# A change to a kernel

A Trainium2 kernel in Tile. Each change is traced through the code before it is run; then its result is given, and at the end why.

## The inputs

From the reference program:

~~~python
kernel_name = 'mk_recurrent_d2_jaxref_r8_8e7c6c'
~~~

The reference program's inputs, by name, type and shape:

~~~text
L0_attn_x: float32 [1, 2048, 128]
L0_attn_Wq: float32 [128, 128]
L0_attn_bq: float32 [128]
L0_attn_Wk: float32 [128, 128]
L0_attn_bk: float32 [128]
L0_attn_Wv: float32 [128, 128]
L0_attn_bv: float32 [128]
L0_ffn_Wqkv: float32 [384, 128]
L0_ffn_bqkv: float32 [384]
L0_ffn_Wo: float32 [128, 128]
L0_ffn_bo: float32 [128]
L0_ffn_g1: float32 [128]
L0_ffn_be1: float32 [128]
L0_ffn_g2: float32 [128]
L0_ffn_be2: float32 [128]
L0_ffn_Wg: float32 [8, 128]
L0_ffn_W1: float32 [8, 128, 512]
L0_ffn_b1: float32 [8, 512]
L0_ffn_W2: float32 [8, 512, 128]
L0_ffn_b2: float32 [8, 128]
L1_attn_W_qkv: float32 [128, 384]
L1_attn_W_out: float32 [128, 128]
L1_ffn_g1: float32 [128]
L1_ffn_g2: float32 [128]
L1_ffn_Wq: float32 [128, 128]
L1_ffn_Wkc: float32 [32, 128]
L1_ffn_Wvc: float32 [32, 128]
L1_ffn_Wo: float32 [128, 128]
L1_ffn_Wr: float32 [8, 128]
L1_ffn_expert_bias: float32 [8]
L1_ffn_sW1: float32 [128, 128]
L1_ffn_sW2: float32 [128, 128]
L1_ffn_sW3: float32 [128, 128]
L1_ffn_eW1: float32 [8, 128, 128]
L1_ffn_eW2: float32 [8, 128, 128]
L1_ffn_eW3: float32 [8, 128, 128]
~~~

## The kernel

This version passes the check below.

~~~python
import math
from contextlib import ExitStack
import numpy as np
import concourse.bass as bass
import concourse.tile as tile
from concourse import mybir
from concourse.masks import make_identity
from concourse._compat import with_exitstack
F32 = mybir.dt.float32
F32R = mybir.dt.float32r
I32 = mybir.dt.int32
U8 = mybir.dt.uint8
AF = mybir.ActivationFunctionType
ALU = mybir.AluOpType
AX = mybir.AxisListType
PSUM = bass.MemoryType.PSUM
P = 128
T = 2048
NT = T // P
G = 4
NG = NT // G
GW = G * P
E = 8
FC = 4
H0 = 4
DK = P // H0
H1 = 16
HD = P // H1
CS = 64
NC = T // CS
GC = GW // CS
KR = 3 * DK + 2
NS = NT + E - 1
SLOTS = NS * P
WROW = 2 * FC * P + FC + P
NEG = -1.0e38
PACKS = {
    "gate0": [("wv", P), ("woT", P), ("wgT", E), ("bv", 1), ("g1", 1), ("be1", 1)],
    "attn0": [("wqT", P), ("wkT", P), ("wvT", P), ("bq", 1), ("bk", 1)],
    "layer1": [
        ("wqkv", 3 * P), ("wout", P), ("wqT", P), ("wkcT", 3 * DK), ("wvcT", DK), ("woT", P),
        ("wrT", E), ("eb", E), ("g1", 1), ("g2", 1),
    ],
}
ROWS = [("bo", P), ("g1", P), ("be1", P), ("g2", P), ("be2", P), ("bv", P)]
@with_exitstack
def two_layers(ctx: ExitStack, tc: tile.TileContext, a: dict, out: bass.AP):
    nc = tc.nc
    consts = ctx.enter_context(tc.tile_pool(name="consts", bufs=1))
    weights = ctx.enter_context(tc.tile_pool(name="weights", bufs=1))
    keep = ctx.enter_context(tc.tile_pool(name="keep", bufs=1))
    small = ctx.enter_context(tc.tile_pool(name="small", bufs=4))
    dram = ctx.enter_context(tc.tile_pool(name="dram", bufs=1, space=bass.MemoryType.DRAM))
    pss = ctx.enter_context(ExitStack())
    ps_s = pss.enter_context(tc.tile_pool(name="ps_s", bufs=2, space=PSUM))
    ps_t = pss.enter_context(tc.tile_pool(name="ps_t", bufs=2, space=PSUM))
    ps_o = pss.enter_context(tc.tile_pool(name="ps_o", bufs=2, space=PSUM))
    xs = keep.tile([P, NT, P], F32, tag="xs", name="xs")
    x_in = a["x"].rearrange("(n p) d -> p n d", p=P)
    def load_x(g):
        sl = slice(g * G, (g + 1) * G)
        nc.sync.dma_start(xs[:, sl, :], x_in[:, sl, :])
    l0s = ExitStack()
    l0 = l0s.enter_context(tc.tile_pool(name="l0", bufs=1))
    def pack(name, eng, pool):
        parts = PACKS[name]
        t = pool.tile([P, sum(w for _, w in parts)], F32, tag=name, name=name)
        eng.dma_start(t, a[name])
        lo = 0
        out = {}
        for part, w in parts:
            out[part] = t[:, lo : lo + w]
            lo += w
        return out
    load_x(0)
    wg0 = pack("gate0", nc.scalar, l0)
    load_x(1)
    rows_t = l0.tile([P, sum(w for _, w in ROWS)], F32, tag="rows", name="rows")
    nc.scalar.dma_start(rows_t, a["rows"].partition_broadcast(P))
    rows, lo = {}, 0
    for name, w in ROWS:
        rows[name] = rows_t[:, lo : lo + w]
        lo += w
    load_x(2)
    wa0 = pack("attn0", nc.scalar, l0)
    load_x(3)
    ident = consts.tile([P, P], F32, tag="ident", name="ident")
    make_identity(nc, ident)
    sorted_in = dram.tile([SLOTS, P], F32, tag="sorted_in", name="sorted_in")
    sorted_out = dram.tile([SLOTS, P], F32, tag="sorted_out", name="sorted_out")
    zero = consts.tile([P, P], F32, tag="zero", name="zero")
    nc.vector.memset(zero, 0.0)
    nc.sync.dma_start(
        sorted_in.rearrange("(n p) d -> p n d", p=P), zero.unsqueeze(1).to_broadcast([P, NS, P])
    )
    causal = consts.tile([P, P], F32, tag="causal", name="causal")
    nc.gpsimd.memset(causal, 0.0)
    nc.gpsimd.affine_select(
        out=causal, in_=causal, compare_op=ALU.is_ge, fill=NEG, base=0,
        pattern=[[-1, P]], channel_multiplier=1,
    )
    before_t = consts.tile([P, P], F32, tag="before_t", name="before_t")
    nc.gpsimd.memset(before_t, 1.0)
    nc.gpsimd.affine_select(
        out=before_t, in_=before_t, compare_op=ALU.is_gt, fill=0.0, base=0,
        pattern=[[1, P]], channel_multiplier=-1,
    )
    ones_t = consts.tile([P, P], F32, tag="ones_t", name="ones_t")
    nc.vector.memset(ones_t, 1.0)
    rev = consts.tile([P, E], F32, tag="rev", name="rev")
    for e in range(E):
        nc.gpsimd.memset(rev[:, e : e + 1], float(E - e))
    part_i = consts.tile([P, 1], I32, tag="part_i", name="part_i")
    part_f = consts.tile([P, 1], F32, tag="part_f", name="part_f")
    nc.gpsimd.iota(part_i, pattern=[[0, 1]], base=0, channel_multiplier=1)
    nc.vector.tensor_copy(part_f, part_i)
    first_i = consts.tile([P, NS], I32, tag="first_i", name="first_i")
    first_f = consts.tile([P, NS], F32, tag="first_f", name="first_f")
    nc.gpsimd.iota(first_i, pattern=[[P, NS]], base=0, channel_multiplier=0)
    nc.vector.tensor_copy(first_f, first_i)
    def evac(i, dst, src):
        if i % 2 == 0:
            nc.vector.tensor_copy(dst, src)
        else:
            nc.scalar.copy(dst, src)
    def moments(src, tiles, name):
        mv = small.tile([P, len(tiles), 2], F32, tag="mv", name=f"mv_{name}", bufs=6)
        for i, n in enumerate(tiles):
            st = small.tile([P, 6], F32, tag="st", name=f"st_{name}_{n}")
            nc.vector.bn_stats(st, src[:, n, :])
            nc.vector.bn_aggr(mv[:, i, :], st)
        return mv
    def rsqrt(v, eps, name):
        shape = [P, v.shape[1]]
        ve = small.tile(shape, F32, tag="rs_ve", name=f"ve_{name}")
        vh = small.tile(shape, F32, tag="rs_vh", name=f"vh_{name}")
        t = small.tile(shape, F32, tag="rs_t", name=f"t_{name}")
        r = small.tile(shape, F32, tag="rs_r", name=f"r_{name}", bufs=6)
        nc.vector.tensor_scalar(ve, v, eps, None, ALU.add)
        nc.vector.tensor_scalar(vh, ve, -0.5, None, ALU.mult)
        nc.vector.tensor_scalar(
            r.bitcast(I32), ve.bitcast(I32), -0.5, float(0x5F3759DF), ALU.mult, ALU.add
        )
        for _ in range(3):
            nc.vector.tensor_tensor(t, r, r, ALU.mult)
            nc.vector.tensor_tensor(t, t, vh, ALU.mult)
            nc.vector.scalar_tensor_tensor(r, t, 1.5, r, ALU.add, ALU.mult)
        return r
    def normalize(dst, src, g, eps, name):
        tiles = list(range(g * G, (g + 1) * G))
        mv = moments(src, tiles, f"{name}_{g}")
        r = rsqrt(mv[:, :, 1], eps, f"{name}_{g}")
        mr = small.tile([P, G], F32, tag="mr", name=f"mr_{name}_{g}", bufs=6)
        nc.vector.scalar_tensor_tensor(mr, mv[:, :, 0], -1.0, r, ALU.mult, ALU.mult)
        for i, n in enumerate(tiles):
            nc.gpsimd.tensor_scalar(
                dst[:, n, :], src[:, n, :], r[:, i : i + 1], mr[:, i : i + 1], ALU.mult, ALU.add
            )
        return mv, r
    def transpose_group(src, g, name):
        tp = ps_t.tile([P, GW], F32, tag="tp", name=f"tp_{name}_{g}")
        for j in range(G):
            nc.tensor.transpose(tp[:, j * P : (j + 1) * P], src[:, g * G + j, :], ident)
        return tp
    def project(w, rhs, name, m=P):
        ps = ps_o.tile([P, GW], F32, tag="po", name=name)
        nc.tensor.matmul(ps[:m, :], lhsT=w, rhs=rhs, start=True, stop=True)
        return ps
    def project_tokens(lhs, w, g, width, name):
        ps = ps_o.tile([P, GW], F32, tag="po", name=name)
        for j in range(G):
            n = g * G + j
            nc.tensor.matmul(
                ps[:, j * width : (j + 1) * width], lhsT=lhs[:, n * P : (n + 1) * P], rhs=w,
                start=True, stop=True,
            )
        return ps[:, : G * width].rearrange("p (j w) -> p j w", j=G)
    def spread(row, shape=(P, G, P)):
        return row.unsqueeze(1).to_broadcast(list(shape))
    def first_of_largest(v, pool, name, nt=NT):
        mx = pool.tile([P, nt], F32, tag=f"fl_mx{nt}", name=f"flm_{name}", bufs=2)
        oh = pool.tile([P, nt, E], F32, tag=f"fl_oh{nt}", name=f"flo_{name}", bufs=2)
        cm = pool.tile([P, nt], F32, tag=f"fl_cm{nt}", name=f"flc_{name}", bufs=2)
        whole = [P, nt, E]
        nc.vector.tensor_reduce(mx, v, AX.X, ALU.max)
        nc.vector.tensor_tensor(oh, v, mx.unsqueeze(2).to_broadcast(whole), ALU.is_equal)
        nc.vector.tensor_tensor(oh, oh, rev.unsqueeze(1).to_broadcast(whole), ALU.mult)
        nc.vector.tensor_reduce(cm, oh, AX.X, ALU.max)
        nc.vector.tensor_tensor(oh, oh, cm.unsqueeze(2).to_broadcast(whole), ALU.is_equal)
        return mx, oh
    def gate_stream(z, s, g):
        sl = slice(g * G, (g + 1) * G)
        th = l0.tile([P, G, P], F32, tag="th", name=f"th_{z.name}_{g}", bufs=2)
        nc.scalar.activation(th, z[:, sl, :], AF.Tanh, scale=0.5)
        nc.vector.scalar_tensor_tensor(th, th, 1.0, z[:, sl, :], ALU.add, ALU.mult)
        nc.vector.scalar_tensor_tensor(th, th, 0.5, s[:, sl, :], ALU.mult, ALU.mult)
        nc.vector.tensor_tensor(xs[:, sl, :], xs[:, sl, :], th, ALU.add)
    wf = l0.tile([P, P], F32, tag="wf", name="wf")
    bf_r = l0.tile([P, P], F32, tag="bf_r", name="bf_r")
    bv_b = l0.tile([P, P], F32, tag="bv_b", name="bv_b")
    ps = ps_o.tile([P, GW], F32, tag="po", name="wf_ps")
    nc.tensor.matmul(ps[:, :P], lhsT=wg0["wv"], rhs=wg0["woT"], start=True, stop=True)
    nc.vector.tensor_tensor(wf, ps[:, :P], ident, ALU.add)
    nc.vector.tensor_copy(bv_b, wg0["bv"].to_broadcast([P, P]))
    ps = ps_o.tile([P, GW], F32, tag="po", name="bf_ps")
    nc.tensor.matmul(ps[:, :P], lhsT=bv_b, rhs=wg0["woT"], start=True, stop=True)
    nc.vector.tensor_tensor(bf_r, ps[:, :P], rows["bo"], ALU.add)
    xn = l0.tile([P, NT, P], F32, tag="xn", name="xn0")
    xnT = l0.tile([P, T], F32, tag="xnT", name="xnT0")
    y = l0.tile([P, NT, P], F32, tag="y", name="y0")
    yT = l0.tile([P, T], F32, tag="yT", name="yT0")
    lg = l0.tile([P, NT, E], F32, tag="lg", name="lg0")
    qT = l0.tile([P, T], F32, tag="qT", name="qT0")
    kT = l0.tile([P, T], F32, tag="kT", name="kT0")
    val = l0.tile([P, NT, P + 1], F32, tag="val", name="val0")
    s0 = l0.tile([P, NT, P], F32, tag="s0", name="s0")
    nc.vector.memset(val[:, :, P : P + 1], 1.0)
    def f_x(g):
        normalize(xn, xs, g, 1e-5, "x0")
    def f_xt(g):
        cols = slice(g * GW, (g + 1) * GW)
        nc.scalar.copy(xnT[:, cols], transpose_group(xn, g, "xn0"))
        ps = project_tokens(xnT, wf, g, P, f"y0_{g}")
        nc.vector.tensor_tensor(y[:, g * G : (g + 1) * G, :], ps, spread(bf_r), ALU.add)
    def f_qkv(g):
        cols = slice(g * GW, (g + 1) * GW)
        ps = project(wa0["wqT"], xnT[:, cols], f"q0_{g}")
        nc.vector.tensor_scalar(
            qT[:, cols], ps, wa0["bq"], 1.0 / math.sqrt(P), ALU.add, ALU.mult
        )
        ps = project(wa0["wkT"], xnT[:, cols], f"k0_{g}")
        nc.scalar.activation(kT[:, cols], ps, AF.Identity, bias=wa0["bk"])
        ps = project_tokens(xnT, wa0["wvT"], g, P, f"v0_{g}")
        nc.scalar.copy(val[:, g * G : (g + 1) * G, 0:P], ps)
    def f_y(g):
        normalize(y, y, g, 1e-5, "y0")
    def f_yt(g):
        cols = slice(g * GW, (g + 1) * GW)
        tp = transpose_group(y, g, "y0")
        nc.scalar.activation(
            yT[:, cols], tp, AF.Identity, bias=wg0["be1"], scale=wg0["g1"]
        )
        ps = project_tokens(yT, wg0["wgT"], g, E, f"lg0_{g}")
        nc.vector.tensor_copy(lg[:, g * G : (g + 1) * G, :], ps)
    for s in range(NG + 3):
        for lag, f in ((3, f_yt), (2, f_y), (1, f_xt), (2, f_qkv), (0, f_x)):
            if 0 <= s - lag < NG:
                f(s - lag)
    _, sel = first_of_largest(lg, l0, "g0")
    sel2 = sel.rearrange("p n e -> p (n e)")
    ahead = ps_o.tile([P, GW], F32, tag="po", name="ahead")
    nc.tensor.matmul(ahead[:, :P], lhsT=before_t, rhs=sel2, start=True, stop=True)
    count = ps_o.tile([P, GW], F32, tag="po", name="count")
    nc.tensor.matmul(count[:, :P], lhsT=ones_t, rhs=sel.rearrange("p n e -> p e n"), start=True, stop=True)
    cum = l0.tile([P, E * NT + 1], F32, tag="cum", name="cum")
    nc.vector.memset(cum[:, 0:1], 0.0)
    nc.vector.tensor_tensor_scan(
        cum[:, 1:], ones_t, count[:, :P], 0.0, ALU.mult, ALU.add
    )
    lo_e = cum[:, 0 : E * NT].rearrange("p (e n) -> p e n", e=E)[:, :, 0]
    hi_e = cum[:, 1:].rearrange("p (e n) -> p e n", e=E)[:, :, NT - 1]
    room = small.tile([P, E], F32, tag="room", name="room")
    nc.vector.tensor_tensor(room, hi_e, lo_e, ALU.subtract)
    nc.vector.tensor_scalar(room, room, 1.0 / P, 127.0 / 256.0, ALU.mult, ALU.add)
    nc.vector.tensor_scalar(room, room, 8388608.0, None, ALU.add)
    nc.vector.tensor_scalar(room, room, 8388608.0, float(P), ALU.subtract, ALU.mult)
    ends = small.tile([P, E], F32, tag="ends", name="ends")
    nc.vector.tensor_tensor_scan(ends, ones_t[:, :E], room, 0.0, ALU.mult, ALU.add)
    shift = small.tile([P, E], F32, tag="shift", name="shift")
    nc.vector.tensor_tensor(shift, ends, room, ALU.subtract)
    nc.vector.tensor_tensor(shift, shift, lo_e, ALU.subtract)
    whole = [P, NT, E]
    place = l0.tile(whole, F32, tag="place", name="place")
    nc.vector.tensor_tensor(
        place, ahead[:, :P].rearrange("p (n e) -> p n e", e=E),
        cum[:, 0 : E * NT].rearrange("p (e n) -> p n e", e=E), ALU.add,
    )
    nc.vector.tensor_tensor(place, place, shift.unsqueeze(1).to_broadcast(whole), ALU.add)
    nc.vector.tensor_tensor(place, place, sel, ALU.mult)
    slot = l0.tile([P, NT], I32, tag="slot", name="slot")
    slot_f = small.tile([P, NT], F32, tag="slot_f", name="slot_f")
    nc.vector.tensor_reduce(slot_f, place, AX.X, ALU.add)
    nc.vector.tensor_copy(slot, slot_f)
    for n in range(NT):
        ins = nc.gpsimd.indirect_dma_start(
            out=sorted_in[:, :], out_offset=bass.IndirectOffsetOnAxis(ap=slot[:, n : n + 1], axis=0),
            in_=y[:, n, :], in_offset=None,
        )
        tc.declare_no_dep(ins.ins, group="scatter", reason="rows of their own")
        tc.add_to_no_dep_group("scatter", ins.ins)
    owner = l0.tile([P, NS, E], F32, tag="owner", name="owner")
    nc.vector.tensor_tensor(
        owner, ends.unsqueeze(1).to_broadcast([P, NS, E]),
        first_f.unsqueeze(2).to_broadcast([P, NS, E]), ALU.is_le,
    )
    owned = small.tile([P, NS], F32, tag="owned", name="owned")
    nc.vector.tensor_reduce(owned, owner, AX.X, ALU.add)
    nc.vector.tensor_scalar(owned, owned, float(E - 1), float(P), ALU.min, ALU.mult)
    wrow = l0.tile([P, NS], I32, tag="wrow", name="wrow")
    nc.vector.tensor_scalar(wrow, owned, part_f, None, ALU.add)
    def causal_scores(n):
        width = (n + 1) * P
        q = qT[:, n * P : (n + 1) * P]
        halves = [(lo, min(lo + 1024, width)) for lo in range(0, width, 1024)]
        mx = small.tile([P, 2], F32, tag="mx", name=f"mx{n}")
        pr = l0.tile([P, T], F32, tag="probs", name=f"probs{n}", bufs=2)
        held = []
        for i, (lo, hi) in enumerate(halves):
            s = ps_s.tile([P, 1024], F32, tag="s", name=f"s{n}_{i}")
            for c in range(lo, hi, 512):
                ce = min(c + 512, hi)
                nc.tensor.matmul(
                    s[:, c - lo : ce - lo], lhsT=q, rhs=kT[:, c:ce], start=True, stop=True
                )
            if hi == width:
                d = s[:, hi - lo - P : hi - lo]
                nc.vector.tensor_tensor(d, d, causal, ALU.add)
            nc.vector.tensor_reduce(
                mx[:, i : i + 1], s[:, : hi - lo], AX.X, ALU.max, negate=len(halves) == 1
            )
            held.append((lo, hi, s))
        neg = mx[:, 0:1]
        if len(halves) == 2:
            neg = small.tile([P, 1], F32, tag="neg", name=f"neg{n}")
            nc.vector.tensor_reduce(neg, mx, AX.X, ALU.max, negate=True)
        for lo, hi, s in held:
            nc.scalar.activation(pr[:, lo:hi], s[:, : hi - lo], AF.Exp, bias=neg)
        return pr
    def causal_close(n, pr):
        nk = n + 1
        po = ps_o.tile([P, GW], F32, tag="po", name=f"av{n}")
        blocks = [list(range(lo, min(lo + G, nk))) for lo in range(0, nk, G)]
        def turn(i):
            tp = ps_t.tile([P, GW], F32, tag="tp", name=f"pt{n}_{i}")
            for j, k in enumerate(blocks[i]):
                nc.tensor.transpose(
                    tp[:, j * P : (j + 1) * P], pr[:, k * P : (k + 1) * P], ident
                )
            pt = l0.tile([P, GW], F32, tag="pt", name=f"pts{n}_{i}", bufs=3)
            w = len(blocks[i]) * P
            evac(i, pt[:, :w], tp[:, :w])
            return pt
        turned = turn(0)
        for i, ks in enumerate(blocks):
            pt = turned
            if i + 1 < len(blocks):
                turned = turn(i + 1)
            yield
            for j, k in enumerate(ks):
                nc.tensor.matmul(
                    po[:, : P + 1], lhsT=pt[:, j * P : (j + 1) * P], rhs=val[:, k, :],
                    start=k == 0, stop=k == nk - 1,
                )
        rec = small.tile([P, 1], F32, tag="rec", name=f"rec{n}")
        nc.vector.reciprocal(rec, po[:, P : P + 1])
        nc.vector.scalar_tensor_tensor(
            s0[:, n, :], po[:, :P], rec, rows["bv"], ALU.mult, ALU.add
        )
    def causal_rows(tiles):
        before = None
        for n in tiles:
            pr = causal_scores(n)
            yield
            if before is not None:
                yield from causal_close(*before)
            before = (n, pr)
        yield from causal_close(*before)
    y2 = l0.tile([P, NT, P], F32, tag="y2", name="y2")
    wts, xts, hts, outs = {}, {}, {}, {}
    def expert_weights(t):
        w = l0.tile([P, WROW], F32, tag="wt", name=f"wt{t}", bufs=4)
        nc.gpsimd.indirect_dma_start(
            out=w, out_offset=None, in_=a["f0_experts"],
            in_offset=bass.IndirectOffsetOnAxis(ap=wrow[:, t : t + 1], axis=0),
        )
        wts[t] = w
    def expert_rows(t):
        k = min(G, NS - t)
        xr = l0.tile([P, G, P], F32, tag="xr", name=f"xr{t}", bufs=2)
        nc.sync.dma_start(
            xr[:, :k, :],
            sorted_in[t * P : (t + k) * P, :].rearrange("(n p) d -> p n d", p=P),
        )
        return xr, k
    def expert_turn(t, xr, k):
        tp = ps_t.tile([P, GW], F32, tag="tp", name=f"xt{t}")
        for j in range(k):
            nc.tensor.transpose(tp[:, j * P : (j + 1) * P], xr[:, j, :], ident)
        xt = l0.tile([P, GW], F32, tag="xt", name=f"xts{t}", bufs=2)
        nc.vector.tensor_scalar(
            xt[:, : k * P], tp[:, : k * P], wg0["g1"], wg0["be1"], ALU.mult, ALU.add
        )
        for j in range(k):
            xts[t + j] = xt[:, j * P : (j + 1) * P]
    def expert_first(t):
        w = wts[t]
        ps = ps_s.tile([P, 1024], F32, tag="s", name=f"eh{t}")
        ht = l0.tile([P, FC, P], F32, tag="ht", name=f"ht{t}", bufs=2)
        for f in range(FC):
            nc.tensor.matmul(
                ps[:, f * P : (f + 1) * P], lhsT=w[:, f * P : (f + 1) * P], rhs=xts[t],
                start=True, stop=True,
            )
        for f in range(FC):
            bias = w[:, 2 * FC * P + f : 2 * FC * P + f + 1]
            if f % 2 == 0:
                nc.scalar.activation(ht[:, f, :], ps[:, f * P : (f + 1) * P], AF.Relu, bias=bias)
            else:
                nc.vector.tensor_scalar(
                    ht[:, f, :], ps[:, f * P : (f + 1) * P], bias, 0.0, ALU.add, ALU.max
                )
        hts[t] = ht
    def expert_second(t):
        w, ht = wts.pop(t), hts.pop(t)
        ps = ps_o.tile([P, GW], F32, tag="po", name=f"eo{t}")
        for f in range(FC):
            nc.tensor.matmul(
                ps[:, :P], lhsT=ht[:, f, :], rhs=w[:, (FC + f) * P : (FC + f + 1) * P],
                start=f == 0, stop=f == FC - 1,
            )
        if t % G == 0:
            outs[t // G] = l0.tile([P, G, P], F32, tag="eo", name=f"eos{t}", bufs=2)
        o = outs[t // G]
        nc.vector.tensor_tensor(o[:, t % G, :], ps[:, :P], w[:, 2 * FC * P + FC :], ALU.add)
        if t % G == G - 1 or t == NS - 1:
            lo, k = t - t % G, t % G + 1
            nc.sync.dma_start(
                sorted_out[lo * P : (lo + k) * P, :].rearrange("(n p) d -> p n d", p=P),
                o[:, :k, :],
            )
    for t in range(3):
        expert_weights(t)
    rowsx = expert_rows(0)
    for _ in causal_rows(range(10)):
        pass
    for t in range(NS + 1):
        if t < NS:
            if t % G == 0:
                expert_turn(t, *rowsx)
                if t + G < NS:
                    rowsx = expert_rows(t + G)
            if t + 3 < NS:
                expert_weights(t + 3)
            expert_first(t)
        if t >= 1:
            expert_second(t - 1)
    moe = l0.tile([P, NT, P], F32, tag="xn", name="moe")
    for n in range(NT):
        nc.gpsimd.indirect_dma_start(
            out=moe[:, n, :], out_offset=None, in_=sorted_out[:, :],
            in_offset=bass.IndirectOffsetOnAxis(ap=slot[:, n : n + 1], axis=0),
        )
    for g in range(NG):
        sl = slice(g * G, (g + 1) * G)
        nc.vector.tensor_tensor(y2[:, sl, :], y[:, sl, :], spread(rows["g1"]), ALU.mult)
        nc.vector.tensor_tensor(y2[:, sl, :], y2[:, sl, :], spread(rows["be1"]), ALU.add)
    for _ in causal_rows(range(10, NT)):
        pass
    for g in range(NG):
        sl = slice(g * G, (g + 1) * G)
        nc.vector.tensor_tensor(moe[:, sl, :], moe[:, sl, :], y2[:, sl, :], ALU.add)
        normalize(moe, moe, g, 1e-5, "z0")
        nc.vector.tensor_tensor(moe[:, sl, :], moe[:, sl, :], spread(rows["g2"]), ALU.mult)
        nc.vector.tensor_tensor(moe[:, sl, :], moe[:, sl, :], spread(rows["be2"]), ALU.add)
        gate_stream(moe, s0, g)
    l0s.close()
    wl1 = pack("layer1", nc.sync, weights)
    wqkv1, wout1 = wl1["wqkv"], wl1["wout"]
    f1_wqT, f1_wkc, f1_wvcT, f1_woT = wl1["wqT"], wl1["wkcT"], wl1["wvcT"], wl1["woT"]
    f1_g1, f1_g2, f1_wrT = wl1["g1"], wl1["g2"], wl1["wrT"]
    pss.close()
    xn = keep.tile([P, NT, P], F32, tag="xn1", name="xn1")
    s1 = keep.tile([P, NT, P], F32, tag="s1", name="s1")
    comb = keep.tile([P, NT, E], F32, tag="comb", name="comb")
    nx2T = {}
    at = ExitStack()
    f1 = at.enter_context(tc.tile_pool(name="f1", bufs=1))
    a1 = at.enter_context(tc.tile_pool(name="a1", bufs=1))
    ps_pk = at.enter_context(tc.tile_pool(name="ps_pk", bufs=2, space=PSUM))
    ps_st = at.enter_context(tc.tile_pool(name="ps_st", bufs=2, space=PSUM))
    ps_av = at.enter_context(tc.tile_pool(name="ps_av", bufs=1, space=PSUM))
    ps_ck = at.enter_context(tc.tile_pool(name="ps_ck", bufs=2, space=PSUM))
    def bank(name, pool=None, tag="ck"):
        return (pool or ps_ck).tile([P, GW], F32, tag=tag, name=name)
    def flip(dst, src, tag, name, pool=None, scale=None, i=0):
        tp = bank(f"tp_{name}", pool, tag)
        for j in range(G):
            nc.tensor.transpose(tp[:, j * P : (j + 1) * P], src[:, j, :], ident)
        if scale is not None:
            nc.vector.tensor_scalar(dst, tp, scale, None, ALU.mult)
        else:
            evac(i, dst, tp)
    def onto_tokens(ps, lhs, w, width):
        for j in range(G):
            nc.tensor.matmul(
                ps[:, j * width : (j + 1) * width], lhsT=lhs[:, j * P : (j + 1) * P], rhs=w,
                start=True, stop=True,
            )
        return ps[:, : G * width].rearrange("p (j w) -> p j w", j=G)
    xnT = {}
    qs = f1.tile([KR, NG, H0, GW], F32R, tag="qs", name="qs")
    ks = f1.tile([KR, T], F32R, tag="ks", name="ks")
    nc.gpsimd.memset(ks[3 * DK :, :].bitcast(F32), 1.0)
    val = f1.tile([P, NT, DK], F32, tag="val", name="val2")
    ones = ones_t[:, :DK]
    scale = 1.0 / math.sqrt(DK)
    for g in range(NG):
        cols = slice(g * GW, (g + 1) * GW)
        tiles = slice(g * G, (g + 1) * G)
        mv, r = normalize(xn, xs, g, 1e-5, "x1")
        ms = small.tile([P, G], F32, tag="ms", name=f"ms_r1_{g}")
        nc.vector.tensor_tensor(ms, r, r, ALU.mult)
        nc.vector.tensor_tensor(ms, ms, mv[:, :, 1], ALU.mult)
        r = rsqrt(ms, 1e-6, f"r1_{g}")
        nx = f1.tile([P, G, P], F32, tag="nx", name=f"nx_{g}", bufs=2)
        for j in range(G):
            nc.gpsimd.tensor_scalar(
                nx[:, j, :], xn[:, g * G + j, :], r[:, j : j + 1], 0.0, ALU.mult, ALU.add
            )
        nxT = f1.tile([P, GW], F32, tag="nxT", name=f"nxT_{g}", bufs=2)
        flip(nxT, nx, "st", f"nx_{g}", ps_st, scale=f1_g1)
        xnT[g] = keep.tile([P, GW], F32, tag="xT", name=f"xnT1_{g}", bufs=NG + 1)
        flip(xnT[g], xn[:, tiles, :], "ck", f"xn1_{g}", i=1)
        ps = bank(f"q2_{g}", ps_pk, "pk")
        nc.tensor.matmul(ps, lhsT=f1_wqT, rhs=nxT, start=True, stop=True)
        qh = f1.tile([P, GW], F32R, tag="qh", name=f"qh_{g}", bufs=2)
        ql = f1.tile([P, GW], F32R, tag="ql", name=f"ql_{g}", bufs=2)
        nc.scalar.mul(qh, ps, scale)
        nc.vector.scalar_tensor_tensor(ql, ps, scale, qh.bitcast(F32), ALU.mult, ALU.subtract)
        for h in range(H0):
            part = slice(h * DK, (h + 1) * DK)
            for i, t in enumerate((qh, qh, ql)):
                nc.sync.dma_start(
                    qs[i * DK : (i + 1) * DK, g, h, :].bitcast(F32), t[part, :].bitcast(F32)
                )
        ps = bank(f"k2_{g}", ps_pk, "pk")
        nc.tensor.matmul(ps[: 3 * DK, :], lhsT=f1_wkc, rhs=nxT, start=True, stop=True)
        nc.scalar.copy(ks[: 3 * DK, cols], ps[: 3 * DK, :])
        low = slice(DK, 2 * DK)
        nc.vector.tensor_tensor(ks[low, cols], ps[low, :], ks[low, cols].bitcast(F32), ALU.subtract)
        nc.scalar.copy(val[:, tiles, :], onto_tokens(bank(f"v2_{g}"), nxT, f1_wvcT, DK))
    hmask = a1.tile([P, H1], F32, tag="hmask", name="hmask")
    sel1 = a1.tile([GC, GW], F32, tag="sel1", name="sel1")
    for m, pattern, cm, w in (
        (hmask, [[-HD, H1]], 1, HD),
        (sel1, [[1, GW]], -CS, CS),
    ):
        nc.gpsimd.memset(m, 1.0)
        nc.gpsimd.affine_select(
            out=m, in_=m, compare_op=ALU.is_ge, fill=0.0, base=0,
            pattern=pattern, channel_multiplier=cm,
        )
        nc.gpsimd.affine_select(
            out=m, in_=m, compare_op=ALU.is_ge, fill=0.0, base=w - 1,
            pattern=[[-pattern[0][0], pattern[0][1]]], channel_multiplier=-cm,
        )
    late_f = a1.tile([P, CS], F32, tag="late_f", name="late_f")
    late = a1.tile([P, CS], U8, tag="late", name="late")
    nc.gpsimd.memset(late_f, 1.0)
    for c in range(2):
        v = late_f[c * CS : (c + 1) * CS, :]
        nc.gpsimd.affine_select(
            out=v, in_=v, compare_op=ALU.is_gt, fill=0.0, base=0,
            pattern=[[1, CS]], channel_multiplier=-1,
        )
    nc.vector.tensor_copy(late, late_f)
    masked = a1.tile([P, 1], F32, tag="masked", name="masked")
    nc.gpsimd.memset(masked, -65000.0)
    vbs = []
    for b in range(2):
        vb = a1.tile([P, GC, H1 // 2, 2, HD + 1], F32, tag=f"vb{b}", name=f"vb{b}")
        nc.gpsimd.memset(vb, 0.0)
        for i in range(2):
            nc.gpsimd.memset(vb[i * CS : (i + 1) * CS, :, :, i, HD : HD + 1], 1.0)
        vbs.append(vb)
    cumk = a1.tile([P, NC + 1], F32, tag="cumk", name="cumk")
    cumv = a1.tile([P, NC + 1], F32, tag="cumv", name="cumv")
    nc.vector.memset(cumk[:, 0:1], 0.0)
    nc.vector.memset(cumv[:, 0:1], 0.0)
    whole = [P, H1 // 2, CS]
    def chunk_group(g):
        c0 = g * GC
        qT = a1.tile([P, GW], F32, tag="qT", name=f"qT1_{g}", bufs=2)
        kT = a1.tile([P, GW], F32, tag="kT", name=f"kT1_{g}", bufs=2)
        ps = bank(f"q1_{g}")
        nc.tensor.matmul(ps, lhsT=wqkv1[:, 0:P], rhs=xnT[g], start=True, stop=True)
        nc.scalar.mul(qT, ps, HD**-0.5)
        yield
        ps = bank(f"k1_{g}")
        nc.tensor.matmul(ps, lhsT=wqkv1[:, P : 2 * P], rhs=xnT[g], start=True, stop=True)
        nc.scalar.copy(kT, ps)
        m = small.tile([P, 2, GC], F32, tag="cm", name=f"cm{g}", bufs=2)
        nc.vector.tensor_reduce(m[:, 0, :], kT.rearrange("p (c k) -> p c k", k=CS), AX.X, ALU.add)
        yield
        ps = bank(f"v1_{g}")
        nc.tensor.matmul(ps, lhsT=wqkv1[:, 2 * P : 3 * P], rhs=xnT[g], start=True, stop=True)
        nc.vector.tensor_reduce(m[:, 1, :], ps.rearrange("p (c k) -> p c k", k=CS), AX.X, ALU.add)
        nc.vector.tensor_scalar(m, m, 1.0 / CS, None, ALU.mult)
        for i, cum in enumerate((cumk, cumv)):
            nc.vector.tensor_tensor_scan(
                cum[:, c0 + 1 : c0 + GC + 1], ones_t[:, :GC], m[:, i, :], cum[:, c0 : c0 + 1],
                ALU.mult, ALU.add,
            )
        ck = a1.tile([P, GC, H1], F32, tag="ckm", name=f"ckm{g}", bufs=2)
        nc.vector.tensor_tensor(
            ck, cumk[:, c0 : c0 + GC].unsqueeze(2).to_broadcast([P, GC, H1]),
            hmask.unsqueeze(1).to_broadcast([P, GC, H1]), ALU.mult,
        )
        yield
        vb = vbs[g % 2]
        for b in range(2):
            ps = ps_ck.tile([P, G, H1 // 2, 2, HD], F32, tag="ck", name=f"vv_{g}_{b}")
            for c in range(G):
                t = (b * G + c) * CS
                for i in range(2):
                    nc.tensor.matmul(
                        ps[i * CS : (i + 1) * CS, c], lhsT=xnT[g][:, t : t + CS],
                        rhs=wqkv1[:, 2 * P : 3 * P], start=True, stop=True,
                    )
            for i in range(2):
                half = slice(i * CS, (i + 1) * CS)
                nc.scalar.copy(vb[half, b * G : (b + 1) * G, :, i, 0:HD], ps[half, :, :, i, :])
            yield
        tp = bank(f"tp_cv{g}")
        nc.tensor.transpose(tp[:GC, :P], cumv[:, c0 : c0 + GC], ident)
        cv = a1.tile([GC, P], F32, tag="cv", name=f"cv{g}", bufs=2)
        nc.vector.tensor_scalar(cv, tp[:GC, :P], 0.5, None, ALU.mult)
        yield
        return qT, kT, vb, ck, cv
    def chunk_scores(n, have):
        qT, kT = have[0], have[1]
        prs, kxs = [], []
        for i in range(2):
            c = (2 * n + i) % GC
            kx = a1.tile([P, H1, CS], F32, tag="kx", name=f"kx{n}_{i}", bufs=3)
            nc.gpsimd.tensor_tensor(
                kx, kT[:, c * CS : (c + 1) * CS].unsqueeze(1).to_broadcast([P, H1, CS]),
                hmask.unsqueeze(2).to_broadcast([P, H1, CS]), ALU.mult,
            )
            kxs.append(kx)
        for b in range(2):
            s = ps_ck.tile(whole, F32, tag="ck", name=f"ls{n}_{b}")
            for i in range(2):
                c = (2 * n + i) % GC
                nc.tensor.matmul(
                    s[i * CS : (i + 1) * CS], lhsT=qT[:, c * CS : (c + 1) * CS],
                    rhs=kxs[i][:, b * 8 : (b + 1) * 8, :], start=True, stop=True,
                )
            nc.vector.copy_predicated(
                s, late.unsqueeze(1).to_broadcast(whole), masked.unsqueeze(2).to_broadcast(whole)
            )
            mx = small.tile([P, H1 // 2], F32, tag="lmx", name=f"lmx{n}_{b}")
            nc.vector.tensor_reduce(mx, s, AX.X, ALU.max, negate=True)
            pr = a1.tile(whole, F32, tag="lp", name=f"lp{n}_{b}", bufs=4)
            for h in range(H1 // 2):
                nc.scalar.activation(pr[:, h, :], s[:, h, :], AF.Exp, bias=mx[:, h : h + 1])
            prs.append(pr)
            yield
        return prs
    def chunk_close(n, prs, have):
        qT, _, vb, ck, cv = have
        pts = []
        for b in range(2):
            tp = ps_ck.tile([P, G, P], F32, tag="ck", name=f"ltp{n}_{b}")
            for j in range(G):
                nc.tensor.transpose(tp[:, j, :], prs[b][:, 2 * j : 2 * j + 2, :], ident)
            pt = a1.tile([P, G, P], F32, tag="lpt", name=f"lpt{n}_{b}", bufs=3)
            nc.scalar.copy(pt, tp)
            pts.append(pt)
            yield
        no = H1 * (HD + 1)
        po = bank(f"lo{n}")
        for i in range(2):
            c = (2 * n + i) % GC
            half = slice(i * CS, (i + 1) * CS)
            for hp in range(H1 // 2):
                w = 2 * (HD + 1)
                nc.tensor.matmul(
                    po[half, hp * w : (hp + 1) * w], lhsT=pts[hp // G][:, hp % G, half],
                    rhs=vb[:, c, hp], start=True, stop=True,
                )
            nc.tensor.matmul(
                po[half, no : no + H1], lhsT=qT[:, c * CS : (c + 1) * CS], rhs=ck[:, c, :],
                start=True, stop=True,
            )
        nc.tensor.matmul(
            po[:, no + H1 : no + H1 + P], lhsT=sel1[:, n % G * P : (n % G + 1) * P], rhs=cv,
            start=True, stop=True,
        )
        loc = po[:, :no].rearrange("p (h w) -> p h w", h=H1)
        rec = small.tile([P, H1], F32, tag="lrec", name=f"lrec{n}")
        sg = small.tile([P, H1], F32, tag="lsg", name=f"lsg{n}")
        nc.vector.reciprocal(rec, loc[:, :, HD])
        nc.scalar.activation(sg, po[:, no : no + H1], AF.Tanh, scale=0.5)
        nc.vector.tensor_scalar(sg, sg, 0.5, 0.5, ALU.mult, ALU.add)
        heads = [P, H1, HD]
        o = s1[:, n, :].rearrange("p (h d) -> p h d", h=H1)
        cr = small.tile(heads, F32, tag="lcr", name=f"lcr{n}")
        nc.vector.tensor_tensor(
            o, loc[:, :, 0:HD], rec.unsqueeze(2).to_broadcast(heads), ALU.mult
        )
        nc.vector.tensor_tensor(
            cr, po[:, no + H1 : no + H1 + P].rearrange("p (h d) -> p h d", h=H1),
            sg.unsqueeze(2).to_broadcast(heads), ALU.mult,
        )
        nc.gpsimd.tensor_tensor(o, o, cr, ALU.add)
        yield
    def chunk_out(g):
        tiles = slice(g * G, (g + 1) * G)
        oT1 = a1.tile([P, GW], F32, tag="oT1", name=f"oT1_{g}")
        flip(oT1, s1[:, tiles, :], "ck", f"o1_{g}", i=1)
        yield
        nc.scalar.copy(s1[:, tiles, :], onto_tokens(bank(f"s1_{g}"), oT1, wout1, P))
        yield
    def chunked():
        before = None
        for g in range(NG):
            have = yield from chunk_group(g)
            for n in range(g * G, (g + 1) * G):
                prs = yield from chunk_scores(n, have)
                if before is not None:
                    yield from chunk_close(*before)
                    if before[0] % G == G - 1:
                        yield from chunk_out(before[0] // G)
                before = (n, prs, have)
        yield from chunk_close(*before)
        yield from chunk_out(NG - 1)
    def peaks(b):
        mx = small.tile([P, H0, G, NG], F32, tag="mx2", name=f"mx2_{b}", bufs=2)
        for h in range(H0):
            for j in range(G):
                q = qs[: 3 * DK, b, h, j * P : (j + 1) * P]
                for i in range(NG):
                    s = bank(f"pk{b}_{h}_{j}_{i}", ps_pk, "pk")
                    nc.tensor.matmul(
                        s, lhsT=q, rhs=ks[: 3 * DK, i * GW : (i + 1) * GW], start=True, stop=True
                    )
                    nc.vector.tensor_reduce(mx[:, h, j, i : i + 1], s, AX.X, ALU.max)
                    yield
        neg = small.tile([P, H0, G], F32, tag="neg2", name=f"neg2_{b}", bufs=2)
        nhl = small.tile([P, 2, H0 * G], F32R, tag="nhl", name=f"nhl_{b}", bufs=2)
        nc.vector.tensor_reduce(neg, mx, AX.X, ALU.max, negate=True)
        neg = neg.rearrange("p h j -> p (h j)")
        nc.vector.tensor_copy(nhl[:, 0, :], neg)
        nc.vector.tensor_tensor(nhl[:, 1, :], neg, nhl[:, 0, :].bitcast(F32), ALU.subtract)
        yield
        tp = bank(f"tp_n{b}", ps_pk, "pk")
        rows = 2 * H0 * G
        nc.tensor.transpose(
            tp[:rows, :P], nhl.rearrange("p i r -> p (i r)").bitcast(F32), ident
        )
        nt = small.tile([rows, P], F32R, tag="nt", name=f"nt_{b}", bufs=2)
        nc.vector.tensor_copy(nt, tp[:rows, :P])
        nc.sync.dma_start(
            qs[3 * DK :, b, :, :].rearrange("i h (j q) -> i (h j) q", q=P).bitcast(F32),
            nt.bitcast(F32),
        )
    steps = [(b, k) for b in range(NG) for k in range(NT)]
    exs, boths, accs, oTs = {}, {}, {}, {}
    def scores_of(i, h):
        b, k = steps[i]
        if h == 0:
            exs[i] = f1.tile([P, H0, GW], F32, tag="ex", name=f"ex{b}_{k}", bufs=3)
        s = bank(f"st{b}_{k}_{h}", ps_st, "st")
        nc.tensor.matmul(
            s, lhsT=ks[:, k * P : (k + 1) * P], rhs=qs[:, b, h, :], start=True, stop=True
        )
        nc.scalar.activation(exs[i][:, h, :], s, AF.Exp)
    def values_of(i):
        b, k = steps[i]
        if k == 0:
            accs[b] = [bank(f"{t}{b}", ps_av, t) for t in ("av2", "to2")]
        for h in range(H0):
            nc.tensor.matmul(
                accs[b][0][h * DK : (h + 1) * DK, :], lhsT=val[:, k, :], rhs=exs[i][:, h, :],
                start=k == 0, stop=k == NT - 1,
            )
        if k % 2 == 1:
            one, two = exs.pop(i - 1), exs.pop(i)
            boths[i] = []
            for h in (0, 2):
                both = f1.tile([P, 2, GW], F32, tag="both", name=f"both{b}_{k}_{h}", bufs=3)
                nc.gpsimd.tensor_tensor(both, one[:, h : h + 2], two[:, h : h + 2], ALU.add)
                boths[i].append(both)
    def totals_of(i):
        b, k = steps[i]
        both = boths.pop(i)
        for h in range(H0):
            nc.tensor.matmul(
                accs[b][1][h * DK : (h + 1) * DK, :], lhsT=ones, rhs=both[h // 2][:, h % 2, :],
                start=k == 1, stop=k == NT - 1,
            )
        if k == NT - 1:
            av, to = accs.pop(b)
            o = f1.tile([P, GW], F32, tag="oT", name=f"oT2_{b}", bufs=2)
            nc.vector.tensor_copy(o, av)
            rec = f1.tile([P, GW], F32, tag="rec2", name=f"rec2_{b}")
            nc.vector.reciprocal(rec, to)
            nc.vector.tensor_tensor(o, o, rec, ALU.mult)
            oTs[b] = o
    def first_two(g, lg):
        each = [P, G, E]
        m0 = small.tile([P, G], F32, tag="m0", name=f"m0_{g}")
        nc.vector.tensor_reduce(m0, lg, AX.X, ALU.max)
        nc.vector.tensor_tensor(lg, lg, m0.unsqueeze(2).to_broadcast(each), ALU.subtract)
        nc.scalar.activation(lg, lg, AF.Exp)
        nc.vector.tensor_reduce(m0, lg, AX.X, ALU.add)
        nc.vector.reciprocal(m0, m0)
        nc.vector.tensor_tensor(lg, lg, m0.unsqueeze(2).to_broadcast(each), ALU.mult)
        p1, oh1 = first_of_largest(lg, small, f"r1_{g}", G)
        nc.vector.scalar_tensor_tensor(lg, oh1, -4.0, lg, ALU.mult, ALU.add)
        p2, oh2 = first_of_largest(lg, small, f"r2_{g}", G)
        e2 = small.tile([P, G], F32, tag="e2", name=f"e2_{g}")
        c1 = small.tile([P, G], F32, tag="c1", name=f"c1_{g}")
        nc.vector.tensor_tensor(e2, p2, p1, ALU.subtract)
        nc.scalar.activation(e2, e2, AF.Exp)
        nc.vector.tensor_scalar(c1, e2, 1.0, None, ALU.add)
        nc.vector.reciprocal(c1, c1)
        nc.vector.tensor_tensor(e2, e2, c1, ALU.mult)
        nc.vector.tensor_tensor(oh1, oh1, c1.unsqueeze(2).to_broadcast(each), ALU.mult)
        nc.vector.tensor_tensor(oh2, oh2, e2.unsqueeze(2).to_broadcast(each), ALU.mult)
        nc.vector.tensor_tensor(comb[:, g * G : (g + 1) * G, :], oh1, oh2, ALU.add)
    def route(g):
        sl = slice(g * G, (g + 1) * G)
        ps = onto_tokens(bank(f"ao2_{g}"), oTs.pop(g), f1_woT, P)
        nc.vector.tensor_tensor(xn[:, sl, :], ps, xn[:, sl, :], ALU.add)
        yield
        mv = moments(xn, list(range(g * G, (g + 1) * G)), f"r2_{g}")
        ms = small.tile([P, G], F32, tag="ms", name=f"ms_r2_{g}")
        nc.vector.tensor_tensor(ms, mv[:, :, 0], mv[:, :, 0], ALU.mult)
        nc.vector.tensor_tensor(ms, ms, mv[:, :, 1], ALU.add)
        r = rsqrt(ms, 1e-6, f"r2_{g}")
        nx = f1.tile([P, G, P], F32, tag="nx", name=f"nx2_{g}", bufs=2)
        for j in range(G):
            nc.vector.tensor_scalar(
                nx[:, j, :], xn[:, g * G + j, :], r[:, j : j + 1], None, ALU.mult
            )
        yield
        nx2T[g] = keep.tile([P, GW], F32, tag="xT", name=f"nx2T_{g}", bufs=NG + 1)
        flip(nx2T[g], nx, "ck", f"nx2_{g}", scale=f1_g2)
        yield
        ps = onto_tokens(bank(f"lg1_{g}"), nx2T[g], f1_wrT, E)
        lg = small.tile([P, G, E], F32, tag="lg1", name=f"lg1s_{g}")
        nc.vector.tensor_tensor(lg, ps, spread(wl1["eb"], (P, G, E)), ALU.add)
        yield
        first_two(g, lg)
        yield
    def turns(gen, n):
        for _ in range(n):
            if next(gen, "end") == "end":
                break
    ck = chunked()
    pk = peaks(0)
    for _ in range(NG * H0 * G + 2):
        turns(pk, 1)
        turns(ck, 1)
    ta = iter(())
    for i in range(len(steps) + 4):
        if i < len(steps):
            b, k = steps[i]
            if k == 0 and b + 1 < NG:
                pk = peaks(b + 1)
            for h in range(H0):
                scores_of(i, h)
                if h == 1 or h == 3:
                    turns(pk, 2 + (k % 4 == 0))
                    turns(ck, 1)
        if 0 <= i - 1 < len(steps):
            values_of(i - 1)
        if 0 <= i - 4 < len(steps) and steps[i - 4][1] % 2 == 1:
            totals_of(i - 4)
            if steps[i - 4][1] == NT - 1:
                ta = route(steps[i - 4][0])
        if i < len(steps):
            turns(ta, 1)
    turns(ck, 1000)
    turns(ta, 100)
    at.close()
    mo = ctx.enter_context(tc.tile_pool(name="mo", bufs=3))
    f1_w = mo.tile([P, E + 1, 3, P], F32, tag="f1_w", name="f1_w", bufs=1)
    for lo in range(0, E + 1, 3):
        nc.sync.dma_start(f1_w[:, lo : lo + 3], a["f1_experts"][:, lo : lo + 3])
    ps_gu = ctx.enter_context(tc.tile_pool(name="ps_gu", bufs=2, space=PSUM))
    ps_eo = ctx.enter_context(tc.tile_pool(name="ps_eo", bufs=4, space=PSUM))
    def second1(e, g, hT):
        ps = onto_tokens(bank(f"eo1_{e}_{g}", ps_eo, "eo1"), hT, f1_w[:, e, 2, :], P)
        if e == 0:
            sl = slice(g * G, (g + 1) * G)
            nc.vector.tensor_tensor(xn[:, sl, :], ps, xn[:, sl, :], ALU.add)
            return
        for j in range(G):
            n = g * G + j
            nc.vector.scalar_tensor_tensor(
                xn[:, n, :], ps[:, j, :], comb[:, n, e - 1 : e], xn[:, n, :], ALU.mult, ALU.add
            )
    def finish_group(g):
        sl = slice(g * G, (g + 1) * G)
        nc.scalar.activation(xn[:, sl, :], xn[:, sl, :], AF.Silu)
        nc.vector.tensor_tensor(xn[:, sl, :], xn[:, sl, :], s1[:, sl, :], ALU.mult)
        nc.vector.tensor_tensor(xs[:, sl, :], xs[:, sl, :], xn[:, sl, :], ALU.add)
        nc.sync.dma_start(out.rearrange("(n p) d -> p n d", p=P)[:, sl, :], xs[:, sl, :])
    before = None
    for g in range(NG):
        for e in range(E + 1):
            ps = ps_gu.tile([P, 2, GW], F32, tag="gu", name=f"gu_{e}_{g}")
            for i in range(2):
                nc.tensor.matmul(
                    ps[:, i, :], lhsT=f1_w[:, e, i, :], rhs=nx2T[g], start=True, stop=True
                )
            hT = mo.tile([P, GW], F32, tag="h1", name=f"h1_{e}_{g}")
            nc.scalar.activation(hT, ps[:, 0, :], AF.Silu)
            nc.vector.tensor_tensor(hT, ps[:, 1, :], hT, ALU.mult)
            if before is not None:
                second1(*before)
                if before[0] == E:
                    finish_group(before[1])
            before = (e, g, hT)
    second1(*before)
    finish_group(NG - 1)
def _layout(d):
    col = lambda b: b.reshape(P, 1)
    f0 = {k[7:]: v for k, v in d.items() if k.startswith("L0_ffn_")}
    f1 = {k[7:]: v for k, v in d.items() if k.startswith("L1_ffn_")}
    a0 = {k[8:]: v for k, v in d.items() if k.startswith("L0_attn_")}
    parts = {
        "gate0": {
            "wv": f0["Wqkv"][2 * P : 3 * P], "woT": f0["Wo"].T, "wgT": f0["Wg"].T,
            "bv": col(f0["bqkv"][2 * P : 3 * P]), "g1": col(f0["g1"]), "be1": col(f0["be1"]),
        },
        "attn0": {
            "wqT": a0["Wq"].T, "wkT": a0["Wk"].T, "wvT": a0["Wv"].T,
            "bq": col(a0["bq"]), "bk": col(a0["bk"]),
        },
        "layer1": {
            "wqkv": d["L1_attn_W_qkv"], "wout": d["L1_attn_W_out"], "wqT": f1["Wq"].T,
            "wkcT": np.concatenate([f1["Wkc"].T] * 3, axis=1), "wvcT": f1["Wvc"].T,
            "woT": f1["Wo"].T, "wrT": f1["Wr"].T, "eb": np.broadcast_to(f1["expert_bias"], (P, E)),
            "g1": col(f1["g1"]), "g2": col(f1["g2"]),
        },
    }
    out = {
        name: np.concatenate([parts[name][part] for part, _ in widths], axis=1)
        for name, widths in PACKS.items()
    }
    rows = {
        "bo": f0["bo"], "g1": f0["g1"], "be1": f0["be1"], "g2": f0["g2"], "be2": f0["be2"],
        "bv": a0["bv"],
    }
    out["rows"] = np.concatenate([rows[name] for name, _ in ROWS])
    out["x"] = a0["x"].reshape(T, P)
    out["f0_experts"] = np.concatenate(
        [
            f0["W1"],
            f0["W2"].reshape(E, FC, P, P).transpose(0, 2, 1, 3).reshape(E, P, FC * P),
            f0["b1"].reshape(E, FC, P).transpose(0, 2, 1),
            np.broadcast_to(f0["b2"][:, None, :], (E, P, P)),
        ],
        axis=2,
    ).reshape(E * P, WROW)
    out["f1_experts"] = np.stack(
        [
            np.concatenate([f1[f"sW{i}"].T[:, None, :], f1[f"eW{i}"].transpose(2, 0, 1)], axis=1)
            for i in (1, 3, 2)
        ],
        axis=2,
    )
    return {name: np.ascontiguousarray(v) for name, v in out.items()}
def kernel(**inputs):
    import concourse.bacc as bacc
    from concourse.bass_utils import run_bass_kernel_spmd
    arrays = _layout({name: np.asarray(v) for name, v in inputs.items()})
    nc = bacc.Bacc("TRN2", target_bir_lowering=False, num_devices=1)
    aps = {
        name: nc.dram_tensor(
            f"in_{name}_dram", v.shape, mybir.dt.from_np(v.dtype), kind="ExternalInput"
        ).ap()
        for name, v in arrays.items()
    }
    out = nc.dram_tensor("out_0_dram", (T, P), F32, kind="ExternalOutput").ap()
    with tile.TileContext(nc) as tc:
        two_layers(tc, aps, out)
    r = run_bass_kernel_spmd(
        nc, [{f"in_{name}_dram": v for name, v in arrays.items()}], core_ids=[0]
    )
    return r.results[0]["out_0_dram"].reshape(1, T, P)
~~~

## The check

Each version is built for the chip and then run in the instruction-level simulator with its race detector on. The run must end, and the outputs must be finite and agree with the reference within bounds. A version can fail by a data race, a semaphore race, a deadlock, NaN or inf, wrong values, a read of memory that it has not written, or a refusal by the build. The simulator fills memory that was never written with NaN and refuses most reads of bytes that still belong to an earlier tile. Tile gives a tile its slot at its first write; tiles of one tag take their slots in the order in which the code first writes them, while other ready work may be reordered; a deadlock over slots is found when the kernel is built.

## Change 1, to the kernel above

~~~diff
--- before.py
+++ after.py
@@ -759,28 +759,27 @@
     exs, boths, accs, oTs = {}, {}, {}, {}
     def scores_of(i, h):
         b, k = steps[i]
-        if h == 0:
-            exs[i] = f1.tile([P, H0, GW], F32, tag="ex", name=f"ex{b}_{k}", bufs=3)
+        if h % 2 == 0:
+            exs[i, h // 2] = f1.tile([P, 2, GW], F32, tag="ex", name=f"ex{b}_{k}_{h}", bufs=7)
         s = bank(f"st{b}_{k}_{h}", ps_st, "st")
         nc.tensor.matmul(
             s, lhsT=ks[:, k * P : (k + 1) * P], rhs=qs[:, b, h, :], start=True, stop=True
         )
-        nc.scalar.activation(exs[i][:, h, :], s, AF.Exp)
+        nc.scalar.activation(exs[i, h // 2][:, h % 2, :], s, AF.Exp)
     def values_of(i):
         b, k = steps[i]
         if k == 0:
             accs[b] = [bank(f"{t}{b}", ps_av, t) for t in ("av2", "to2")]
         for h in range(H0):
             nc.tensor.matmul(
-                accs[b][0][h * DK : (h + 1) * DK, :], lhsT=val[:, k, :], rhs=exs[i][:, h, :],
+                accs[b][0][h * DK : (h + 1) * DK, :], lhsT=val[:, k, :], rhs=exs[i, h // 2][:, h % 2, :],
                 start=k == 0, stop=k == NT - 1,
             )
         if k % 2 == 1:
-            one, two = exs.pop(i - 1), exs.pop(i)
             boths[i] = []
-            for h in (0, 2):
+            for h in range(2):
                 both = f1.tile([P, 2, GW], F32, tag="both", name=f"both{b}_{k}_{h}", bufs=3)
-                nc.gpsimd.tensor_tensor(both, one[:, h : h + 2], two[:, h : h + 2], ALU.add)
+                nc.gpsimd.tensor_tensor(both, exs.pop((i - 1, h)), exs.pop((i, h)), ALU.add)
                 boths[i].append(both)
     def totals_of(i):
         b, k = steps[i]
@@ -849,32 +848,33 @@
         for _ in range(n):
             if next(gen, "end") == "end":
                 break
-    ck = chunked()
-    pk = peaks(0)
-    for _ in range(NG * H0 * G + 2):
-        turns(pk, 1)
-        turns(ck, 1)
-    ta = iter(())
-    for i in range(len(steps) + 4):
-        if i < len(steps):
-            b, k = steps[i]
-            if k == 0 and b + 1 < NG:
-                pk = peaks(b + 1)
-            for h in range(H0):
-                scores_of(i, h)
-                if h == 1 or h == 3:
-                    turns(pk, 2 + (k % 4 == 0))
-                    turns(ck, 1)
-        if 0 <= i - 1 < len(steps):
-            values_of(i - 1)
-        if 0 <= i - 4 < len(steps) and steps[i - 4][1] % 2 == 1:
-            totals_of(i - 4)
-            if steps[i - 4][1] == NT - 1:
-                ta = route(steps[i - 4][0])
-        if i < len(steps):
-            turns(ta, 1)
-    turns(ck, 1000)
-    turns(ta, 100)
+    with tc.manual_schedule():
+        ck = chunked()
+        pk = peaks(0)
+        for _ in range(NG * H0 * G + 2):
+            turns(pk, 1)
+            turns(ck, 1)
+        ta = iter(())
+        for i in range(len(steps) + 4):
+            if i < len(steps):
+                b, k = steps[i]
+                if k == 0 and b + 1 < NG:
+                    pk = peaks(b + 1)
+                for h in range(H0):
+                    scores_of(i, h)
+                    if h == 1 or h == 3:
+                        turns(pk, 2 + (k % 4 == 0))
+                        turns(ck, 1)
+            if 0 <= i - 1 < len(steps):
+                values_of(i - 1)
+            if 0 <= i - 4 < len(steps) and steps[i - 4][1] % 2 == 1:
+                totals_of(i - 4)
+                if steps[i - 4][1] == NT - 1:
+                    ta = route(steps[i - 4][0])
+            if i < len(steps):
+                turns(ta, 1)
+        turns(ck, 1000)
+        turns(ta, 100)
     at.close()
     mo = ctx.enter_context(tc.tile_pool(name="mo", bufs=3))
     f1_w = mo.tile([P, E + 1, 3, P], F32, tag="f1_w", name="f1_w", bufs=1)
~~~

### Trace

1. The diff, hunk by hunk.
 - `scores_of`: tag `ex` in pool `f1` goes from 3 tiles of `[P, H0, GW]` (8192 bytes per partition) to 7 of `[P, 2, GW]` (4096 bytes). Dictionary key becomes `(i, h // 2)`.
 - `values_of`: the matmul reads `exs[i, h // 2][:, h % 2, :]`; the gpsimd add takes whole half tiles and pops them. Tag `both` stays at `bufs=3`.
 - Driver: the same statements, now inside `with tc.manual_schedule():`. No other text changes. Banks touched: tags `pk`, `st`, `av2`, `to2`, `ck`.

2. Indices. h=0,1 use key `(i, 0)` at columns 0,1 and h=2,3 use `(i, 1)`. The tile is made at h=0 and h=2, before each `AF.Exp` write. With `for h in range(2)`, `both` 0 holds heads 0,1 and `both` 1 holds heads 2,3, and `totals_of` reads `both[h // 2][:, h % 2, :]`. The mapping is unchanged. Each half is popped once, at odd k, after the four value matmuls of that step were traced. `[P, 2, GW]` matches on all three operands of the add, and all are SBUF, so GpSimd may take them. This closes.

3. SBUF space, in bytes per partition with 32-byte padding.
 - consts 2848; weights 914 × 4, padded to 3680; keep 3 × 8192 + 512 + 5 × 2048 = 35328; small about 8640.
 - f1: qs 32768, ks 8192, val 2048, nx, nxT, qh, ql 16384, ex 28672, both 12288, oT and rec2 6144 = 106496.
 - a1: masks and constants 2464, vb 9216, cums 320, qT and kT 8192, ckm and cv 2048, kx 12288, lp 8192, lpt 6144, oT1 2048 = 50912.
 - Sum 207904, against about 208 KiB as the Trainium skill's SBUF page gives it. It fits, with about 4,900 to spare. PSUM use is unchanged: 2+2+2+2 = 8 banks.

4. What the new context does. Its body is not printed. Its name and its use around the hand-interleaved loop say that the traced order is to be kept instead of being rearranged by the scheduler. Two readings are possible: one global order, or the written order on each engine. The question for each rotating tag is then whether a slot's old readers are traced before its new writer or, failing that, whether the engines can still get there.

5. Tag `ex`, 7 slots. Half number m = 2i + h//2 gets a slot once all but six of the earlier halves are released. At i=4: halves 8 and 9 need three of the halves 0 to 3 released. All four are read last in `values_of(1)`, traced at i=2. At i=6: halves 12, 13 need seven of the halves 0 to 7 released, whose last reads are in `values_of(1)` at i=2 and `values_of(3)` at i=4. At most 6 halves are live, when `values_of` of an odd step runs. The tag closes as far as traced order goes, provided the adds themselves can run.

6. Tag `both`, 3 slots. `values_of(i - 1)` makes two tiles for each odd step j at trip i = j+1. `totals_of(i - 4)` reads them at i = j+4. The next pair, for j+2, is made at i = j+3, one trip before.
 - i=2: j=1 takes slots 0 and 1.
 - i=4: j=3, h=0 takes slot 2. j=3, h=1 needs slot 0, still holding `both0_1_0`.
 - The readers of `both0_1_0` are the matmuls of `totals_of(1)`, traced at i=5.
 So four tiles are live against three slots. With one global order the add at i=4 waits for an instruction that stands later in that order: a cycle. The same recurs at every later pair within a block.

7. Could the per-engine reading save it? At i=4 the blocked instruction is on GpSimd; TensorE still may go on through `scores_of(5, h)` and `values_of(4)` to `totals_of(1)`. It is saved unless some TensorE instruction in between needs GpSimd work queued after the add. The candidate is `chunk_scores`, where `nc.gpsimd.tensor_tensor(kx, ...)` feeds the `ls` matmul in the same turn.
 - Turns of `chunked()`: `chunk_group` 6, `chunk_scores` 2, `chunk_close` 3, `chunk_out` 2. Group 0 uses 6+2+15 = 23; group 1 uses 28, ending at 51. Group 2: group 52–57, scores of n=8 at 58–59, close of 7 at 60–62, out 63–64, n=9 at 65–66.
 - The first loop runs `NG * H0 * G + 2` = 66 turns. Trip i of the main loop then runs turns 67+2i and 68+2i.
 - Next: close of 8 at 67–69, n=10 at 70–71, close of 9 at 72–74, n=11 at 75–76, close of 10 at 77–79, group 3 at 80–85, n=12 scores at 86.
 - The kx turn at 75 falls in i=4, before that trip's `values_of`, and is harmless. Turn 86 is the second of i=9.
 - At i=8 `values_of(7)` issues its second add, which waits for `totals_of(5)`, traced at the end of i=9. The kx writes of n=12 stand behind that add, and the Trainium skill describes the GPSIMD queue as strict FIFO. The `ls12` matmul stands on TensorE before `totals_of(5)` and needs kx. Matmuls keep program order. GpSimd waits for TensorE and TensorE for GpSimd.

8. Tags `av2` and `to2`, 1 slot each. At k=0 of block 1 (step 16) `values_of(16)` runs at i=17 and writes the new `av2`. The old one is read by `nc.vector.tensor_copy(o, av)` in `totals_of(15)`, at i=19. In a global order this is another cycle. Per engine: the copy sits on VectorE behind the reduces of `peaks(2)` traced at i=18 and 19, which need TensorE matmuls behind the blocked `av2` matmul. `turns(pk, ...)` runs 2 turns at each of two places, 3 where `k % 4 == 0`; `peaks(2)`, begun at i=16, has 64 peak turns, so it is still producing there. That also closes into a cycle on its own.

9. The remaining places. `kx` (3) holds two tiles whose matmuls are traced in the same scores turns. `lp` (4) holds two pairs: the older is read by `chunk_close` before the next scores. `lpt` (3): the two readers stand in the same close. `xT` (5): `nx2T[0]` takes the free fifth slot; `nx2T[1]` replaces `xnT1_0`, long finished. `ck`, `pk` and `st` banks are consumed within the turn or call that fills them. These close.

10. Why the version before the change does not meet this: the same counts of 3 and 1 stand there, but the scheduler may move `totals_of` work and the `av` copy ahead of the later writers, since they are independent ready work. Fixing the order takes that freedom away while `both` and `av2` keep lags longer than their slots allow.

11. Weighing. Indices, operands and space are sound. The fault met first under one global order is the second `both` tile at i=4; under per-engine order it is the `both`–`kx` cycle across i=8 and i=9, followed by `av2` at i=17. Either reading gives a wait that nothing can satisfy, which Tile finds over slots when it builds. The only doubt is an unseen meaning of `manual_schedule` that still lets instructions move. The forecast is a deadlock.

Verdict before the run: it deadlocks (chance of passing: 7 in 100).

### Result

The version deadlocked.

~~~text
DeadlockException: Deadlock detected!
Tile both0_7_1_4104 (needed by I-4105, InstTensorTensor from kernel.py::782) is waiting for a slot of tag 'both' of pool 'f1' (bufs=3); all of that tag's slots are held by both0_5_0_3993, both0_5_1_3995, both0_7_0_4102.
If the tiles on a line above must be live at the same time, raise bufs= for their tag or give some of them another tag.
  line 980, in kernel: with tile.TileContext(nc) as tc:
~~~

## Why change 1 failed

Another version passed the same check. Against the failing version (the hunks that bear on the fault; 2 others are left out):

~~~diff
--- before.py
+++ after.py
@@ -769,34 +769,35 @@
     def values_of(i):
         b, k = steps[i]
         if k == 0:
-            accs[b] = [bank(f"{t}{b}", ps_av, t) for t in ("av2", "to2")]
+            accs[b] = bank(f"av2{b}", ps_av, "av2")
         for h in range(H0):
             nc.tensor.matmul(
-                accs[b][0][h * DK : (h + 1) * DK, :], lhsT=val[:, k, :], rhs=exs[i, h // 2][:, h % 2, :],
+                accs[b][h * DK : (h + 1) * DK, :], lhsT=val[:, k, :], rhs=exs[i, h // 2][:, h % 2, :],
                 start=k == 0, stop=k == NT - 1,
             )
+        if k == NT - 1:
+            oTs[b] = f1.tile([P, GW], F32, tag="oT", name=f"oT2_{b}", bufs=2)
+            nc.vector.tensor_copy(oTs[b], accs.pop(b))
         if k % 2 == 1:
             boths[i] = []
             for h in range(2):
-                both = f1.tile([P, 2, GW], F32, tag="both", name=f"both{b}_{k}_{h}", bufs=3)
+                both = f1.tile([P, 2, GW], F32, tag="both", name=f"both{b}_{k}_{h}", bufs=4)
                 nc.gpsimd.tensor_tensor(both, exs.pop((i - 1, h)), exs.pop((i, h)), ALU.add)
                 boths[i].append(both)
     def totals_of(i):
         b, k = steps[i]
         both = boths.pop(i)
+        if k == 1:
+            sums[b] = bank(f"to2{b}", ps_av, "to2")
         for h in range(H0):
             nc.tensor.matmul(
-                accs[b][1][h * DK : (h + 1) * DK, :], lhsT=ones, rhs=both[h // 2][:, h % 2, :],
+                sums[b][h * DK : (h + 1) * DK, :], lhsT=ones, rhs=both[h // 2][:, h % 2, :],
                 start=k == 1, stop=k == NT - 1,
             )
         if k == NT - 1:
-            av, to = accs.pop(b)
-            o = f1.tile([P, GW], F32, tag="oT", name=f"oT2_{b}", bufs=2)
-            nc.vector.tensor_copy(o, av)
             rec = f1.tile([P, GW], F32, tag="rec2", name=f"rec2_{b}")
-            nc.vector.reciprocal(rec, to)
-            nc.vector.tensor_tensor(o, o, rec, ALU.mult)
-            oTs[b] = o
+            nc.vector.reciprocal(rec, sums.pop(b))
+            nc.vector.tensor_tensor(oTs[b], oTs[b], rec, ALU.mult)
     def first_two(g, lg):
         each = [P, G, E]
         m0 = small.tile([P, G], F32, tag="m0", name=f"m0_{g}")
@@ -867,10 +868,10 @@
                         turns(ck, 1)
             if 0 <= i - 1 < len(steps):
                 values_of(i - 1)
-            if 0 <= i - 4 < len(steps) and steps[i - 4][1] % 2 == 1:
-                totals_of(i - 4)
-                if steps[i - 4][1] == NT - 1:
-                    ta = route(steps[i - 4][0])
+            if 0 <= i - 3 < len(steps) and steps[i - 3][1] % 2 == 1:
+                totals_of(i - 3)
+                if steps[i - 3][1] == NT - 1:
+                    ta = route(steps[i - 3][0])
             if i < len(steps):
                 turns(ta, 1)
         turns(ck, 1000)
~~~

The message has `both0_7_1` waiting while `both0_5_0`, `both0_5_1` and `both0_7_0` hold all three slots. `values_of(7)`, traced at i=8, makes the pair for step 7. The step 5 tiles are read by `totals_of(5)`, traced only at i=9, because the lag is `i - 4`. Four tiles are wanted and the tag has `bufs=3`.

What stops TensorE from reaching `totals_of(5)` is not printed; likely the following. At i=9 the chunk turns are 85 and 86, and turn 86 is `chunk_scores(12)`. Its `nc.gpsimd.tensor_tensor(kx, ...)` stands on GpSimd behind the waiting add, and its `ls` matmul, which needs `kx`, stands on TensorE ahead of `totals_of(5)`. The rule, from the code and the message: with order kept per engine, a slot's readers must be reachable without work queued behind the waiting writer. Steps 3 and 5 get through, since turns 77–78 and 81–82 put no GpSimd work ahead of the totals.

The kernel before the change, which passed, has the same `bufs=3` for `both` and the same lag, but no `tc.manual_schedule()`, so ready work could be reordered.

`bufs=4` puts the step 7 tiles into the step 3 slots. With `totals_of(i - 3)` those are read at i=6, before the writes at i=8: a cure. The early `oTs` copy frees `av2` at i=16, before the write at i=17.

On a chip. The build stops while the instructions are being ordered, so no program exists and nothing reaches a chip.

The trace in hindsight. Step 7 decided it: "At i=8 `values_of(7)` issues its second add, which waits for `totals_of(5)`" is the pair of tiles the message names, and its turn count (66 turns, then 85 and 86 at i=9) recounts. Step 6's wait at i=4 was tied to one global order; the message names `both0_7_1`, so that reading is out, settling step 4's doubt in favour of order per engine. Steps 4 and 10 rest on the unprinted body of `manual_schedule`. Step 8's `av2` cycle was not run; the passing version lacks it, as the copy now stands in `values_of`.

To carry over. When a change fixes the traced order of a software pipeline, count for each rotating tag the tiles made before the oldest one's last reader, and if they exceed `bufs`, check whether that reader's engine first needs work queued behind the waiting writer.
